# A change to a kernel

A Trainium2 kernel in raw Bass. Each change is traced through the code before it is run; then its result is given, and at the end why.

## The inputs

From the reference program:

~~~python
kernel_name = 'mk_seq_postln_d1_jaxref_r4_95c1f3'
~~~

The reference program's inputs, by name, type and shape:

~~~text
L0_attn_x: float32 [8, 1024, 256]
L0_attn_w_q: float32 [256, 256]
L0_attn_s_q: float32 []
L0_attn_b_q: float32 [256]
L0_attn_w_k: float32 [256, 256]
L0_attn_s_k: float32 []
L0_attn_b_k: float32 [256]
L0_attn_w_v: float32 [256, 256]
L0_attn_s_v: float32 []
L0_attn_b_v: float32 [256]
L0_attn_w_o: float32 [256, 256]
L0_attn_s_o: float32 []
L0_attn_b_o: float32 [256]
L0_ffn_w_gate: float32 [704, 256]
L0_ffn_w_up: float32 [704, 256]
L0_ffn_w_down: float32 [256, 704]
~~~

## The kernel

This version passes the check below. Parts that the changes do not touch are left out, as marked.

~~~python
import itertools
import math
from contextlib import ExitStack
from dataclasses import dataclass
from typing import Callable
import concourse.bass as bass
from concourse import mybir
F32 = mybir.dt.float32
F32R = mybir.dt.float32r
BF16 = mybir.dt.bfloat16
ALU = mybir.AluOpType
ACT = mybir.ActivationFunctionType
AX = mybir.AxisListType
P = 128
BANK = 512
NB, S, H = 8, 1024, 256
T = NB * S
NH, D = 16, 16
I = 704
BLK = 16
HC = H // P
# ... lines 22 to 24 left out
GP = GH // 2
HALF = P // 2
# ... lines 27 to 30 left out
NTILES = T // P
# ... lines 32 to 35 left out
RING = 3
PR = 3
PAIRS = 3
LOADS = 16 * 4 * SLOTS
NGR = NB * NG
READY = NGR - NG - 1
QH = S // BANK
SB = 16
MU = GH * (S // P)
AHEAD = 6
LEAD = 2 * AHEAD
# ... lines 47 to 53 stand in the diff
FLAT = STEP * 4.0 / 3.0
NUDGE = 1.0 - 2.0 ** -22
PRODUCTS = ((0, 0), (0, 1), (1, 0))
PROJECTED = ((0, 0), (1, 0), (0, 1))
MIDS = ((0.25, 0.5), (0.75, 0.5), (1.25, 0.5), (1.75, 0.5), (2.5, 1.0), (3.5, 1.0), (5.0, 2.0))
@dataclass
class Programs:
# ... lines 61 to 65 left out
class At:
    def __init__(self, r, k, unroll):
        self.r, self.k, self.u = r, k, unroll
    def plus(self, d):
        return At(self.r, self.k + d, self.u)
    def lin(self, a, c=0):
        return a * self.k + c if self.r is None else self.r * (a * self.u) + (a * self.k + c)
    def slot(self, n):
        return self.k % n
# ... lines 75 to 89 left out
def wait(eng, sem, n):
    if isinstance(n, int):
        if n > 0:
            eng.wait_ge(sem, n)
    else:
        assert n.min_val > 0
        eng.wait_ge(sem, n)
# ... lines 97 to 107 left out
def max_column(u):
    half, pair, t = max_tile_at(u)
    return (half * GP + pair) * (S // P) + t
class MaximaOut:
    def __init__(self, turned_rows, mrow, turned, parted, arrived):
        self.turned_rows, self.mrow, self.turned, self.parted, self.arrived = turned_rows, mrow, turned, parted, arrived
    def turn(self, nc, dve, negmax, i):
        wait(dve, self.parted, i.lin(2))
        nc.vector.transpose(self.turned_rows[:, :], negmax[:, i.slot(RING)]).then_inc(self.turned, 1)
    def part(self, nc, pool, i):
        pool.wait_ge(self.turned, i.lin(1, 1))
        wait(pool, self.arrived, i.lin(ARRIVED))
# ... lines 120 to 131 left out
def build(nc, x, w_q, s_q, b_q, w_k, s_k, b_k, w_v, s_v, b_v, w_o, s_o, b_o, w_gate, w_up, w_down, out):
    x_tok = x.rearrange("b s h -> (b s) h")
    out_tok = out.rearrange("b s h -> (b s) h")
    qk_dram = nc.dram_tensor("qk_parts", [2, 2, NB, H, S], F32, kind="Internal").ap()
    ctx_dram = nc.dram_tensor("ctx_raw", [NG, P, T], F32, kind="Internal").ap()
    rden_dram = nc.dram_tensor("rden", [NH, T], F32, kind="Internal").ap()
    ready_dram = nc.dram_tensor("ready", [READY, P, 2 * HC * 2 * P], F32, kind="Internal").ap()
    with ExitStack() as ctx:
        sb = lambda name, shape, dt=F32: ctx.enter_context(nc.sbuf_tensor(name, shape, dt))
        sem = lambda name: ctx.enter_context(nc.semaphore(name))
        local = lambda inner: lambda name, shape, dt=F32: inner.enter_context(nc.sbuf_tensor(name, shape, dt))
        ps = ctx.enter_context(nc.psum_tensor("ps", [P, 8, BANK], F32))
        ident = sb("ident", [P, P])
        wT = sb("wT", [P, 2, HC, H])
        s_all = sb("s_all", [P, 4])
# ... lines 147 to 152 left out
        ks = sb("ks", [P, RING, GP, S], F32R)
# ... lines 154 to 165 left out
        pair_in = [sem(f"pair_in{j}") for j in range(PAIRS)]
# ... lines 167 to 177 left out
        with ExitStack() as inner:
            sbi = local(inner)
            vals = sbi("vals", [P, NTILES, NH, DV])
            first = project(nc, sbi, sem, x_tok, (w_q, w_k, w_v, w_o), (s_q, s_k, s_v, s_o), (b_q, b_k, b_v, b_o),
                            (w_gate, w_up, w_down), amax_w, rcp_w, scales_done, qk_dram, vals, ps, ident, wT, s_all, b_col, b_row, numbers, weights_in, qk_consts_in,
                            vo_consts_in, qs, ks, stack_in, negmax, maxima_out, qk_stored, qk_float,
                            v_ready)
        passing = sb("passing", [P, 3, HC, 2 * P])
        pairs = sb("pairs", [P, PAIRS, 3, HC, 2 * P])
# ... lines 187 to 193 left out
        third = feed(nc, sem, room, fq, buffers, x_tok, ctx_dram, rden_dram, out_tok, ps, ident, wT, s_all, b_row,
                     wguT, wd, wdT, wt_psum, wt_ready, wt_split, numbers, sums, craw_ready, craw_stored, rden_ready, rden_stored,
                     ready_dram, pairs, pair_in, passing_stored)
        with ExitStack() as inner:
            second = attend(nc, local(inner), sem, room, qk_dram, vals, ctx_dram, rden_dram, ps, ident,
                            (w_gate, w_up, w_down), amax_w, rcp_w, scales_done, ffn_w_in, wguT, wdT, qs, ks, stack_in,
                            negmax, maxima_out, qk_stored, qk_float, v_ready, wt_ready, wt_split, craw, sums,
                            craw_ready, craw_stored, rden_ready, rden_stored, x_tok, ready_dram, passing, pairs, pair_in, passing_stored, b_row,
                            [fq[:, j * 4 * H:(j + 1) * 4 * H] for j in range(3)], wd, wt_psum, numbers, spare, third)
        with nc.Block() as block:
            @block.sync
            def _(sp):
                first.sync(sp)
                second.sync(sp)
                third.sync(sp, range(TILES_RUN))
            @block.gpsimd
            def _(pool):
                first.gpsimd(pool)
                second.gpsimd(pool)
                third.gpsimd(pool, range(TILES_RUN))
            @block.tensor
            def _(pe):
                first.tensor(pe)
                second.tensor(pe)
                third.tensor(pe, range(FILL, TILES_RUN))
            @block.scalar
            def _(act):
                first.scalar(act)
                second.scalar(act)
                third.scalar(act, range(FILL, TILES_RUN))
            @block.vector
            def _(dve):
                first.vector(dve)
                second.vector(dve)
                third.vector(dve, range(FILL, TILES_RUN))
def project(nc, sb, sem, x_tok, ws, ss, bs, ffn_ws, amax_w, rcp_w, scales_done, qk_dram, vals, ps, ident, wT, s_all, b_col, b_row, numbers, weights_in,
            qk_consts_in, vo_consts_in, qs, ks, stack_in, negmax, maxima_out, qk_stored, qk_float, v_ready):
    C = BANK
# ... lines 232 to 236 left out
    LAST = NTILES - S // P
# ... lines 238 to 247 left out
    stage = sb("stage", [P, 8 * H])
# ... lines 249 to 281 left out
    def staged(job):
        if job == 2:
            return stage[:, 0:HC * I]
        return stage[0:I // 8, :]
# ... lines 286 to 290 left out
    def sync(sp):
# ... lines 292 to 299 left out
        def first_groups(i):
            for group, first in ((0, S // C), (1, TURN - 4)):
# ... lines 302 to 305 left out
                if first <= i.k < first + len(PARTS_Q):
                    for side, stack in enumerate((qs, ks)):
                        load_stack(sp, At(None, group, RING), side, i.k - first, qk_dram, stack, stack_in)
        def stage_weights(job):
            if job is None:
                return
            wait(sp, scales_done, 3 * job)
# ... lines 313 to 316 left out
        for i in chunks():
# ... lines 318 to 321 left out
            for m in range(4):
                sp.wait_ge(qk_split, i.lin(4, m + 1))
                half = qk_dram[m // 2].rearrange("t b (c p) n -> b c p t n", p=P)
                half = half[bass.ds(i.turn(2, 1), 1), m % 2, :, :, i.slot(2) * C:(i.slot(2) + 1) * C]
                sp.dma_start(half.rearrange("b p t n -> (b p) t n"),
                             parts[:, i.slot(2), m].bitcast(F32)).then_inc(qk_stored[i.slot(2)], 16)
    def gpsimd(pool):
# ... lines 329 to 332 left out
        for m in range(2):
            pool.dma_start(s_all[:, m:m + 1], ss[m].partition_broadcast(P)).then_inc(qk_consts_in[m], 16)
            pool.dma_start(b_col[:, m], bs[m].rearrange("(c p) -> p c", p=P),
                           allow_slow_non_contiguous=True).then_inc(qk_consts_in[m], 16)
        for m in range(2, 4):
            pool.dma_start(s_all[:, m:m + 1], ss[m].partition_broadcast(P)).then_inc(vo_consts_in, 16)
# ... lines 339 to 345 left out
        for half in range(2):
            top = half * HALF
            nc.gpsimd.memset(ks[top + P // 4:top + HALF, :, :, :].bitcast(F32), 1.0).then_inc(ones_ready, 1)
# ... lines 349 to 352 left out
    def tensor(pe):
# ... lines 354 to 362 left out
        def transpose_x(i):
            pe.wait_ge(x_in[i.slot(2)], i.turn(2, 16, 16))
            wait(pe, xT_ready, i.lin(1))
# ... lines 366 to 370 left out
        def max_unit(i, k):
# ... lines 372 to 374 left out
            group, t, pair, bank = unit_at(u)
            if u % MU == 0:
                pe.wait_ge(stack_in[group], LOADS)
            wait(pe, max_read, u)
            for half in range(2):
                rows = slice(half * HALF, half * HALF + KR)
                last = nc.tensor.matmul(ps[:, MX + half, :], qs[rows, group, pair, t * P:(t + 1) * P],
                                        ks[rows, group, pair, bank * BANK:(bank + 1) * BANK],
                                        start=True, stop=True)
            last.then_inc(max_psum, 1)
        def queries_and_keys(i, m):
            wait(pe, qk_float, i.lin(4, m - 1))
# ... lines 387 to 395 left out
        def values(i, j):
            if j % 2 == 0:
                wait(pe, v_ready, i.lin(2, j // 2 - 1))
# ... lines 399 to 409 left out
        for i in chunks():
            if i.k == 1:
                weights_by_input(3)
            if 0 < i.k < NCH - 1:
                transpose_x(i.plus(1))
# ... lines 415 to 419 left out
            if i.k == 0:
                queries_and_keys(i, 1)
                transpose_x(i.plus(1))
# ... lines 423 to 441 left out
    def scalar(act):
        def copy_xT(i):
            act.wait_ge(xT_psum, i.lin(1, 1))
            if i.plus(2).ok(NCH):
                load_chunk(act, i.plus(2))
            wait(act, v_psum, i.lin(2, -2))
            nc.scalar.activation(xh[:, i.slot(2)], ps[:, 0:2, :], ACT.Copy).then_inc(xh_ready, 1)
            nc.scalar.activation(xT[:, i.slot(2)], ps[:, 0:2, :], ACT.Copy).then_inc(xT_ready, 1)
        def copy_weights(m):
            act.wait_ge(wT_psum, m + 1)
            dst = wqk[:, 0, m] if m < 2 else wT[:, m - 2]
            nc.scalar.activation(dst, ps[:, w_bank(m), :].rearrange("p (c o) -> p c o", c=HC),
                                 ACT.Copy).then_inc(wT_ready, 1)
        def copy_qk(i, m):
            act.wait_ge(qk_psum, i.lin(4, m + 1))
            wait(act, qk_split, i.lin(4, m - 1))
            nc.scalar.activation(qf[:, m % 2], ps[:, QK + m % 2, :], ACT.Identity,
                                 bias=b_col[:, m // 2, m % 2:m % 2 + 1],
                                 scale=s_all[:, m // 2:m // 2 + 1])
            nc.scalar.activation(parts[:, i.slot(2), m, 0], ps[:, QK + m % 2, :], ACT.Identity,
                                 bias=b_col[:, m // 2, m % 2:m % 2 + 1],
                                 scale=s_all[:, m // 2:m // 2 + 1]).then_inc(qk_float, 1)
        copy_weights(0)
        copy_xT(At(None, 0, 2))
        copy_weights(1)
        copy_weights(2)
        for i in chunks():
            if i.k == 1:
                copy_weights(3)
            if 0 < i.k < NCH - 1:
                copy_xT(i.plus(1))
            wait(act, qk_stored[i.slot(2)], i.turn(2, 64))
            if i.k == 0:
                act.wait_ge(qk_consts_in[0], 32)
            copy_qk(i, 0)
            copy_qk(i, 1)
            if i.k == 0:
                copy_xT(i.plus(1))
                act.wait_ge(qk_consts_in[1], 32)
            copy_qk(i, 2)
            copy_qk(i, 3)
    def vector(dve):
        def take_max(i, k):
            u = units(i)[k]
            if u is not None:
                group, t, pair, bank = unit_at(u)
                dve.wait_ge(max_psum, u + 1)
                both = halfmax[:, group, bank].rearrange("p (a n) -> p a n", a=2)
                nc.vector.tensor_reduce(both[:, :, pair * (S // P) + t:pair * (S // P) + t + 1], ps[:, MX:MX + 2, :],
                                        AX.X, ALU.max, negate=True).then_inc(max_read, 1)
        def whole_max(group, tiles, done):
            whole, first, second = (a.rearrange("p (h t) -> p h t", t=S // P)[:, :, 0:tiles]
                                    for a in (negmax[:, group], halfmax[:, group, 0], halfmax[:, group, 1]))
            dve.wait_ge(max_read, done)
            nc.vector.tensor_tensor(whole, first, second, ALU.min).then_inc(max_whole, 1)
# ... lines 497 to 509 left out
        def weight_scales(job):
# ... lines 511 to 518 left out
            nc.vector.tensor_scalar(amax_w[0:np_, job, 0:nb], amax_w[0:np_, job, 0:nb], 1.0 / 6.0, 1e-12,
                                    ALU.mult, ALU.max).then_inc(scales_done, 1)
            dve.wait_ge(scales_done, 3 * job + 2)
            nc.vector.reciprocal(rcp_w[0:np_, job, 0:nb], amax_w[0:np_, job, 0:nb]).then_inc(scales_done, 1)
        def values(i, n):
            dve.wait_ge(v_psum, i.lin(2, n + 1))
            for j in (2 * n, 2 * n + 1):
                last = nc.vector.scalar_tensor_tensor(
                    out=vals[:, i.k * TJ + j, :, 0:D],
                    in0=ps[:, VV + n, (j % 2) * H:(j % 2 + 1) * H].rearrange("p (h d) -> p h d", d=D),
                    scalar=s_all[:, 2:3], in1=b_row[:, 0].rearrange("p (h d) -> p h d", d=D),
                    op0=ALU.mult, op1=ALU.add)
# ... lines 531 to 534 left out
        for i in chunks():
# ... lines 536 to 539 left out
            if 0 < i.k < NCH - 1:
                split_x(i.plus(1))
# ... lines 542 to 544 left out
            if i.k == 0:
                split_x(i.plus(1))
                dve.wait_ge(vo_consts_in, 64)
                dve.wait_ge(wT_psum, 3)
            if i.k == NTILES // TJ - S // C:
# ... lines 550 to 558 left out
            weight_scales(scale_job(i.plus(-1)))
# ... lines 560 to 585 left out
def load_ready(sp, p, ready_dram, pairs, pair_in):
    sp.dma_start(pairs[:, p % PAIRS, 0:2], ready_dram[p].rearrange("p (a c n) -> p a c n", a=2, c=HC)
                 ).then_inc(pair_in[p % PAIRS], 16)
def pair_loads(p):
    return sum(16 if q < READY else 80 for q in range(p % PAIRS, p + 1, PAIRS))
def load_stack(eng, i, side, j, qk_dram, stack, stack_in):
# ... lines 592 to 594 left out
    for half in range(2):
        src = groups[part, bass.ds(i.lin(1), 1), half].rearrange("x d j n -> (x d) j n")
        at = half * HALF + j * D
        eng.dma_start(stack[at:at + D, n].bitcast(F32), src).then_inc(stack_in[n], 16)
def load_stacks(eng, i, qk_dram, qs, ks, stack_in):
    for side, stack in enumerate((qs, ks)):
        for j in range(len(PARTS_Q)):
            load_stack(eng, i, side, j, qk_dram, stack, stack_in)
def attend(nc, sb, sem, room, qk_dram, vals, ctx_dram, rden_dram, ps, ident, ffn_ws, amax_w, rcp_w,
           scales_done, ffn_w_in, wguT, wdT, qs, ks, stack_in, negmax, maxima_out, qk_stored, qk_float, v_ready, wt_ready, wt_split, craw, sums,
           craw_ready, craw_stored, rden_ready, rden_stored, x_tok, ready_dram, passing, pairs, pair_in, passing_stored, b_row, fq, wd,
# ... lines 606 to 633 left out
    FILL_ACT = {(NGR - 1) * ST + 6: (1, 1), (NGR - 1) * ST + 8: (2, 2), (NGR - 1) * ST + 11: (2, 1)}
# ... lines 635 to 655 left out
    def maxima(i, s):
        if s < ST - AHEAD:
            return i.plus(1), 2 * (s + AHEAD)
        return i.plus(2), 2 * (s - (ST - AHEAD))
    def sync(sp):
        projections_done(sp)
        def store(i, qh):
# ... lines 663 to 666 left out
            if qh == 0:
                wait(sp, rden_stored, i.lin(16 * QH))
            sp.dma_start(sums[:, qh], craw[D:P:AV, qh, :].rearrange("h (s n) -> h s n", s=SB)
                         ).then_inc(craw_stored[qh], 16)
        def load_passing(p):
# ... lines 672 to 675 left out
            wait(sp, passing_stored, 16 * p)
# ... lines 677 to 681 left out
        for i in groups():
            if i.ok(NGR - 2):
                wait(sp, pv_done, i.lin(ST))
                load_stacks(sp, i.plus(2), qk_dram, qs, ks, stack_in)
# ... lines 686 to 689 left out
            if i.plus(-1).ok(NGR):
                store_rden(sp, i.plus(-1), rden_dram, sums, rden_ready, rden_stored)
            if i.plus(-NG - 1).ok(READY):
# ... lines 693 to 695 left out
            if i.plus(-NG).ok(READY):
                load_passing(i.k - NG)
            if i.ok(NGR - 1):
                maxima_out.into_stack(sp, qs, i.plus(1))
            if i.k == NGR - 3:
                sp.wait_ge(passing_stored, 16 * PAIRS)
                for p in range(PAIRS):
                    load_ready(sp, p, ready_dram, pairs, pair_in)
            if i.ok(NGR):
                store(i, 1)
    def tensor(pe):
        def max_due(i, u):
            if u == 0:
                pe.wait_ge(stack_in[i.slot(RING)], i.turn(RING, LOADS, LOADS))
            wait(pe, max_read, item[i.k, u] - 1)
        def max_bank(i, u, bank):
            half, pair, t = max_tile_at(u)
            rows = slice(half * HALF, half * HALF + KR)
            return nc.tensor.matmul(ps[:, MX + 2 * (item[i.k, u] % 2) + bank, :],
                                    qs[rows, i.slot(RING), pair, t * P:(t + 1) * P],
                                    ks[rows, i.slot(RING), pair, bank * BANK:(bank + 1) * BANK],
                                    start=True, stop=True)
        def score_tile(i, s, n):
# ... lines 719 to 721 left out
            wait(pe, prob_ready, i.lin(ST * GH, scores_due(i, s, n)))
# ... lines 723 to 728 left out
            pair, half = divmod(score_order(i, s)[n], 2)
            rows = slice(half * HALF, half * HALF + KM)
            nc.tensor.matmul(ps[:, score_bank(i, s, n), :],
                             ks[rows, slot, pair, kt * P:(kt + 1) * P],
                             qs[rows, slot, pair, qh * BANK:(qh + 1) * BANK],
# ... lines 734 to 744 left out
        def values(i, s, half):
            qh, kt = divmod(s, KT)
            cols = slice(half * BANK // 2, (half + 1) * BANK // 2)
            if half == 0:
                pe.wait_ge(prob_ready, i.lin(ST * GH, (s + 1) * GH))
                if kt == 0:
                    wait(pe, craw_ready, i.lin(QH, qh))
                if i.k == 0 and s == 0:
                    pe.wait_ge(v_ready, 2 * (T // BANK))
            for h in range(GH):
                last = nc.tensor.matmul(ps[h * AV:h * AV + DV, PV, cols],
                                        vals[:, i.k // NG * KT + kt, i.k % NG * GH + h, :],
                                        prob[:, prob_slot(i, s), h, cols], start=kt == 0 and half == 0,
                                        stop=kt == KT - 1 and half == 1)
            if half == 1:
                last.then_inc(pv_done, 1)
        def weights_across(n):
# ... lines 762 to 767 left out
            if piece == 0:
                wait(pe, wt_split, u)
# ... lines 770 to 775 left out
        for i in groups():
            for s in range(ST - 1 if i.k < 0 else 0, ST):
                ahead = (i.plus(1), 0) if s == ST - 1 else (i, s + 1)
# ... lines 779 to 782 left out
                before = (i, s - 1) if s else (i.plus(-1), ST - 1)
                if number(i, s) >= BARE:
                    max_and_scores(None, None, ahead, 2)
                    for half in range(2):
                        values(*before, half)
# ... lines 788 to 799 left out
        for half in range(2):
            values(At(None, NGR - 1, RING), ST - 1, half)
    def scalar(act):
        def exps(i, s, tiles):
            wait(act, pv_done, i.lin(ST, s - (PR - 1)))
            for n in tiles:
                act.wait_ge(score_psum, i.lin(ST * GH, s * GH + n + 1))
                nc.scalar.activation(prob[:, prob_slot(i, s), score_order(i, s)[n], :],
                                     ps[:, score_bank(i, s, n), :],
                                     ACT.Exp, scale=float(D) ** -0.5).then_inc(prob_ready, 1)
        def copy_values(i, qh):
            act.wait_ge(pv_done, i.lin(ST, (qh + 1) * KT))
            wait(act, craw_stored[qh], i.lin(32))
            nc.scalar.activation(craw[:, qh], ps[:, PV, :], ACT.Copy).then_inc(craw_ready, 1)
        for i in groups():
            for s in range(ST):
                j, t = (i.plus(1), 0) if s == ST - 1 else (i, s + 1)
                before, qh = (i, s // KT - 1) if s else (i.plus(-1), QH - 1)
                if j.ok(NGR):
                    exps(j, t, range(0, GH - 1))
                if s % KT == 0 and before.ok(NGR):
                    copy_values(before, qh)
                if j.ok(NGR):
                    exps(j, t, range(GH - 1, GH))
                if number(i, s) == NGR * ST - 1:
                    nc.scalar.activation(spare[:, :], numbers[:, 0:1], ACT.Silu)
                if number(i, s) in FILL_ACT:
                    k, lag = FILL_ACT[number(i, s)]
                    fill.scalar(act, [k], [lag])
        copy_values(At(None, NGR - 1, RING), QH - 1)
    def vector(dve):
# ... lines 831 to 839 left out
        for i in groups():
            if i.k < 0:
                continue
            for s in range(ST):
# ... lines 844 to 846 left out
                if s == 4 and i.plus(-1).ok(NGR):
                    invert_sums(nc, dve, i.plus(-1), sums, craw_stored, rden_ready)
                j, first = maxima(i, s)
                for u in (first, first + 1):
# ... lines 851 to 856 left out
                    if s == ST - AHEAD and u == 0 and i.ok(NGR - 1):
                        dve.wait_ge(max_read, item[i.k + 1, MU - 1] + 1)
                        maxima_out.turn(nc, dve, negmax, i.plus(1))
        fill.vector(dve, range(FILL))
    def gpsimd(pool):
        n = [0]
        group = [1]
        def link(ins):
            n[0] += 1
            ins.then_inc(fq_chain, 1)
            pool.wait_ge(fq_chain, n[0])
            if n[0] % FQ_PER_GROUP == 0:
                next_maxima()
        def pass_pair(p):
            pool.wait_ge(passing_in, 80 * (p + 1))
            nc.gpsimd.tensor_tensor(passing[:, 0], passing[:, 0], passing[:, 2],
                                    ALU.mult).then_inc(passing_ready, 1)
            for j in range(2):
                last = nc.gpsimd.tensor_tensor(passing[:, 1, j], passing[:, 1, j], b_row[:, 1], ALU.add)
# ... lines 876 to 886 left out
        for job, half in itertools.product(range(3), range(2)):
            w, np_, nb = ffn_weight_jobs(wgu, wd)[job]
            nb = nb // 2
            blocks = slice(half * nb, (half + 1) * nb)
# ... lines 891 to 893 left out
            scale = amax_w[0:np_, job, blocks].unsqueeze(2).to_broadcast([np_, nb, BLK])
            link(nc.gpsimd.tensor_tensor(norm, w, rcp, ALU.mult))
            link(nc.gpsimd.tensor_scalar(w, norm, 0.0, 2.0, ALU.is_gt, ALU.mult))
            link(nc.gpsimd.tensor_tensor(norm, norm, norm, ALU.mult))
            for m, (mid, gain) in enumerate(MIDS):
                dst = mag if m == 0 else tmp
                link(nc.gpsimd.tensor_scalar(dst, norm, mid * mid, gain, ALU.is_gt, ALU.mult))
                if m:
                    link(nc.gpsimd.tensor_tensor(mag, mag, tmp, ALU.add))
            link(nc.gpsimd.tensor_tensor(w, w, mag, ALU.mult))
            link(nc.gpsimd.tensor_tensor(w, w, mag, ALU.subtract))
            link(nc.gpsimd.tensor_tensor(w, w, scale, ALU.mult))
        assert n[0] == FQ_STEPS
        while group[0] < NGR:
            next_maxima()
    return Programs(sync, gpsimd, tensor, scalar, vector)
def feed_buffers(sb):
# ... lines 911 to 918 stand in the diff
    xm = sb("xm", [P, H], BF16)
    xqT = sb("xqT", [P, 2, HC, P], F32R)
    blocks = sb("blocks", [P, 2, 3, NBH + NBX])
    hm = sb("hm", [P, 2, I], BF16)
    hg = sb("hg", [P, I])
    hq = sb("hq", [P, I])
    hT = sb("hT", [P, IC, P])
    fin = sb("fin", [P, 2, H])
    return stats, mv, rstd, centre, bend_of_x, bend_of_h, xm, xqT, blocks, hm, hg, hq, hT, fin
def feed(nc, sem, room, first_room, buffers, x_tok, ctx_dram, rden_dram, out_tok, ps, ident, wT, s_all, b_row, wguT, wd, wdT,
         wt_psum, wt_ready, wt_split, numbers, sums, craw_ready, craw_stored, rden_ready, rden_stored,
         ready_dram, pairs, pair_in, passing_stored):
    NT = T // P
    IC = (I + P - 1) // P
    DN, WO, HT, GU = (0, 7), 1, 2, 4
    U = 7
    NBX, NBH = H // BLK, I // BLK
    RDEN_IN, RDEN_OUT = 6, 8
    RAW = 2 * READY
    def takes(room):
        taken = [0]
        def take(*shape):
            at = taken[0]
            taken[0] = at + math.prod(shape)
            part = room[:, at:taken[0]]
# ... lines 944 to 946 left out
    (stats, mv, rstd, centre, bend_of_x, bend_of_h, xm, xqT, blocks, hm, hg, hq, hT, fin) = buffers
# ... lines 948 to 956 left out
    h = take(I)
    hn = take(2, I)
    z = take(2, H)
    names = ("xb_ready ctx_ready wo_psum wo_used mv1_ready rstd1_ready "
             "x1_ready xsum_ready xgrid_ready xq_ready xt_psum xqT_high xqT_ready xn_ready xm_ready xbend_ready hn_ready hm_ready hbend_ready gate_psum up_psum silu_ready h_made "
             "hsum_ready hgrid_ready hq_ready hT_psum hT_ready dn_read dn_psum z_used mv2_ready rstd2_ready fin_ready "
# ... lines 963 to 968 stand in the diff
    def each(ks):
        return (At(None, k, U) for k in ks)
    def sync(sp, ks):
        def load(t):
            p = t.k // 2
            due(sp, "wo_used", t.lin(1, 2 - 2 * PAIRS))
            if p < READY:
                if p == PAIRS:
# ... lines 977 to 979 left out
                load_ready(sp, p, ready_dram, pairs, pair_in)
            else:
                if p == READY:
                    for qh in range(QH):
                        sp.wait_ge(craw_stored[qh], 32 * NGR)
                    sp.wait_ge(rden_stored, 16 * QH * NGR)
                load_raw(sp, p, x_tok, ctx_dram, rden_dram, pairs[:, p % PAIRS], pair_in[p % PAIRS])
        for i in each(ks):
            if i.k == RDEN_OUT:
                store_rden(sp, At(None, NGR - 1, U), rden_dram, sums, rden_ready, rden_stored)
# ... lines 990 to 996 stand in the diff
                             ).then_inc(stored[t.slot(2)], 16)
        for j in range(2):
            sp.wait_ge(stored[j], 16 * (NT // 2))
    def part_of(t, c):
        return slice(0, P) if c < IC - 1 else slice(t.slot(2) * HALF, (t.slot(2) + 1) * HALF)
    def across(t, c):
        if c < IC - 1:
            return slice(0, P), slice(c * P, (c + 1) * P)
        return slice(0, part_of(t, c).stop), slice(I - part_of(t, c).stop, I)
    def tensor(pe, ks, cs=range(HC)):
        def output_projection(t):
            pair, half = t.k // 2, t.k % 2
            if 0 in cs:
                if t.k < RAW:
                    pe.wait_ge(pair_in[pair % PAIRS], pair_loads(pair))
                else:
                    pe.wait_ge(sems["ctx_ready"], t.k - RAW + 1)
                due(pe, "wo_used", t.lin(1))
            for c in cs:
                last = nc.tensor.matmul(ps[:, WO, 0:H], pairs[:, pair % PAIRS, 0, c, half * P:(half + 1) * P], wT[:, 1, c, :],
                                        start=c == 0, stop=c == HC - 1)
            if HC - 1 in cs:
                last.then_inc(sems["wo_psum"], 1)
        def gate_and_up(t):
# ... lines 1021 to 1024 left out
                for n, (a, b) in enumerate(PRODUCTS):
                    for c in range(HC):
                        last = nc.tensor.matmul(ps[:, GU + n0 // BANK, 0:n1 - n0], xqT[:, a, c, :],
                                                wguT[:, b, c, n0:n1], start=n == 0 and c == 0,
                                                stop=n == len(PRODUCTS) - 1 and c == HC - 1)
                if n0 < I <= n1:
                    last.then_inc(sems["gate_psum"], 1)
            last.then_inc(sems["up_psum"], 1)
        def h_by_width(t):
            due(pe, "hq_ready", t.lin(1, 1))
            for c in (4, 5, 0, 1, 2, 3):
                rows, columns = across(t, c)
                last = nc.tensor.transpose(ps[rows, HT + c // 4, (c % 4) * P:(c % 4 + 1) * P],
                                           hq[:, columns], ident[:, :])
                if c in (3, IC - 1):
                    last.then_inc(sems["hT_psum"], 1)
        def wd_across(n):
            pe.wait_ge(wt_ready, 2 * HC + n)
            for c in (2 * n, 2 * n + 1):
                for tile in range(1 if c < IC - 1 else 2):
                    rows, columns = across(At(None, tile, U), c)
                    if tile == 1:
                        pe.wait_ge(craw_ready, QH * NGR)
                    for o in range(HC):
                        last = nc.tensor.transpose(
                            ps[rows, DN[tile], (c % 2) * H + o * P:(c % 2) * H + (o + 1) * P],
                            wd[:, o, columns], ident[:, :])
            last.then_inc(wt_psum, 1)
        def down(t):
            due(pe, "z_used", t.lin(1, -1))
            if t.k == 0:
                pe.wait_ge(wt_ready, 2 * HC + IC // 2)
            for c in (4, 0, 1, 2, 3):
                if c in (4, 0):
                    pe.wait_ge(sems["hT_ready"], t.lin(2, 1 if c == 4 else 2))
                last = nc.tensor.matmul(ps[:, DN[t.slot(2)], 0:H], hT[:, c, :], wdT[:, c, :],
                                        start=c == 4, stop=False)
            last.then_inc(sems["dn_read"], 1)
            if t.slot(2) == 0:
                return
            for tile in (t.plus(-1), t):
                rows = part_of(tile, IC - 1)
                nc.tensor.matmul(ps[:, DN[tile.slot(2)], 0:H], hT[rows, IC - 1, :], wdT[rows, IC - 1, :],
                                 start=False, stop=True).then_inc(sems["dn_psum"], 1)
        def x1_by_width(t):
            due(pe, "xq_ready", t.lin(1, 1))
            due(pe, "xqT_ready", t.lin(1))
            wait(pe, sems["hT_ready"], min(t.lin(2, 1 - 2 * 3), 2 * NT))
            for c in range(HC):
                last = nc.tensor.transpose(x_across[:, c * P:(c + 1) * P], xq[:, c * P:(c + 1) * P],
# ... lines 1075 to 1104 stand in the diff
        def silu(t):
            due(act, "gate_psum", t.lin(1, 1))
            due(act, "h_made", t.lin(1))
            gate = ps[:, GU:GU + 3, :].rearrange("p b n -> p (b n)")[:, 0:I]
            nc.scalar.activation(sg[:, :], gate, ACT.Silu).then_inc(sems["silu_ready"], 1)
        def copy_hT(t):
            act.wait_ge(sems["hT_psum"], t.lin(2, 1))
            due(act, "dn_read", t.lin(1))
            if t.slot(2) == 0:
                due(act, "dn_psum", t.lin(1))
            rows = part_of(t, IC - 1)
            nc.scalar.activation(hT[:, 4, :], ps[:, HT + 1, 0:P], ACT.Copy)
            nc.scalar.activation(hT[rows, 5, :], ps[rows, HT + 1, P:2 * P],
                                 ACT.Copy).then_inc(sems["hT_ready"], 1)
            act.wait_ge(sems["hT_psum"], t.lin(2, 2))
            nc.scalar.activation(hT[:, 0:4, :].rearrange("p c n -> p (c n)"), ps[:, HT, :],
                                 ACT.Copy).then_inc(sems["hT_ready"], 1)
        def bend_x(t):
            due(act, "xn_ready", t.lin(1, 1))
            nc.scalar.activation(bend_of_x[:, :], xn[:, :], ACT.Square,
                                 scale=BEND).then_inc(sems["xbend_ready"], 1)
            due(act, "xbend_ready", t.lin(1, 1))
            due(act, "xgrid_ready", t.lin(1))
            nc.scalar.activation(xm[:, :], bend_of_x[:, :], ACT.Identity,
                                 bias=numbers[:, 3:4]).then_inc(sems["xm_ready"], 1)
        def bend_h(t):
            n = t.slot(2)
            due(act, "hn_ready", t.lin(1, 1))
            nc.scalar.activation(bend_of_h[:, :], hn[:, n], ACT.Square,
                                 scale=BEND).then_inc(sems["hbend_ready"], 1)
# ... lines 1135 to 1138 left out
        def copy_wd(n):
            act.wait_ge(wt_psum, 2 * HC + n + 1)
            whole = min(2, IC - 1 - 2 * n)
            last = nc.scalar.activation(wdT[:, 2 * n:2 * n + whole, :],
                                        ps[:, DN[0], 0:whole * H].rearrange("p (c o) -> p c o", o=H), ACT.Copy)
            for tile in range(0 if whole == 2 else 2):
                rows = part_of(At(None, tile, U), IC - 1)
                last = nc.scalar.activation(wdT[rows, IC - 1, :], ps[rows, DN[tile], H:2 * H], ACT.Copy)
            last.then_inc(wt_ready, 1)
        def copy_xqT(t):
            due(act, "xt_psum", t.lin(1, 1))
            due(act, "up_psum", t.lin(1))
# ... lines 1151 to 1158 stand in the diff
                    copy_wd(i.k - FILL)
    def vector(dve, ks):
        by = lambda a: a.rearrange("p (n e) -> p n e", e=BLK)
        def link(ins):
            grids[0] += 1
            ins.then_inc(sems["grid_chain"], 1)
        def scale(top, scales):
            dve.wait_ge(sems["grid_chain"], grids[0])
            link(nc.vector.scalar_tensor_tensor(out=scales, in0=top, scalar=1.0 / 6.0,
                                                in1=numbers[:, 2:3].to_broadcast([P, top.shape[1]]), op0=ALU.mult,
                                                op1=ALU.max))
        def invert(scales, inverse):
            dve.wait_ge(sems["grid_chain"], grids[0])
            link(nc.vector.reciprocal(inverse, scales))
        class Grid:
            def __init__(self, t, src, blocks, norm, magic):
                self.t, self.src, self.blocks, self.norm, self.magic = t, src, blocks, norm, magic
            def top(self):
                link(nc.vector.tensor_reduce(self.blocks[:, 0], by(self.src), AX.X, ALU.max,
                                             apply_absolute_value=True))
            def divide(self):
                dve.wait_ge(sems["grid_chain"], grids[0])
                n = self.blocks.shape[2]
                return nc.vector.scalar_tensor_tensor(
                    out=by(self.norm), in0=by(self.src), scalar=NUDGE,
                    in1=self.blocks[:, 2].unsqueeze(2).to_broadcast([P, n, BLK]), op0=ALU.mult,
                    op1=ALU.mult)
            def add(self, bent):
                due(dve, bent, self.t.lin(1, 1))
                return nc.vector.tensor_tensor(self.norm, self.norm, self.magic, ALU.add)
        for i in each(ks):
            if i.k == RDEN_IN:
                invert_sums(nc, dve, At(None, NGR - 1, U), sums, craw_stored, rden_ready)
            t1, t2, t3, t4, t7 = (i.plus(-lag) for lag in (1, 2, 3, 4, 7))
            on1, on2, on3, on4, on7 = (t.ok(NT) for t in (t1, t2, t3, t4, t7))
            gx = Grid(t2, x1[:, t2.slot(U)], xs[:, t2.slot(2)], xn[:, :], xm[:, :])
            n4 = t4.slot(2)
            gh = Grid(t4, h[:, :], hs[:, n4], hn[:, n4], hm[:, n4])
            if on4:
                due(dve, "h_made", t4.lin(1, 1))
                due(dve, "hq_ready", t4.lin(1, -1))
                gh.top()
            if on2:
# ... lines 1202 to 1207 stand in the diff
                                        xqT[:, 0].rearrange("p c n -> p (c n)").bitcast(F32),
                                        ALU.subtract).then_inc(sems["xqT_ready"], 1)
            if on2 or on4:
                which = slice(0 if on4 else NBH, NBH + NBX if on2 else NBH)
                tops, scales, inverses = (blocks[:, i.slot(2), n, which] for n in range(3))
                scale(tops, scales)
                invert(scales, inverses)
            if on2:
                gx.divide().then_inc(sems["xn_ready"], 1)
# ... lines 1217 to 1241 stand in the diff
                                        ALU.subtract).then_inc(sems["xgrid_ready"], 1)
            if on7:
                due(dve, "dn_psum", t7.lin(1, 1))
# ... lines 1245 to 1255 stand in the diff
                up = ps[:, GU:GU + 3, :].rearrange("p b n -> p (b n)")[:, I:2 * I]
# ... lines 1257 to 1264 stand in the diff
            link(nc.gpsimd.tensor_tensor(rstd[:, n, 0:1], mv[:, n, 1:2], numbers[:, 0:1], ALU.add))
            nc.gpsimd.tensor_tensor(rstd[:, n, 1:2], rstd[:, n, 0:1], numbers[:, 1:2],
                                    ALU.pow).then_inc(sems[name], 1)
            link.close()
        for i in each(ks):
            if RAW <= i.k < NT:
                pair, half = i.k // 2, i.k % 2
                pool.wait_ge(pair_in[pair % PAIRS], pair_loads(pair))
                raw, rcp = (pairs[:, pair % PAIRS, part, :, half * P:(half + 1) * P] for part in (0, 2))
                nc.gpsimd.tensor_tensor(raw, raw, rcp, ALU.mult).then_inc(sems["ctx_ready"], 1)
                with_b = pairs[:, pair % PAIRS, 1, half]
                nc.gpsimd.tensor_tensor(with_b, with_b, b_row[:, 1], ALU.add).then_inc(sems["xb_ready"], 1)
            t = i.plus(-1)
            if t.ok(NT):
                due(pool, "mv1_ready", t.lin(1, 1))
                due(pool, "x1_ready", t.lin(1))
                power(t, 0, "pow1_chain", "rstd1_ready")
            t = i.plus(-2)
            if t.ok(NT):
                due(pool, "xgrid_ready", t.lin(1, 1))
                due(pool, "xt_psum", t.lin(1))
                nc.gpsimd.tensor_tensor(xq[:, :].rearrange("p (n e) -> p n e", e=BLK),
                                        xg[:, :].rearrange("p (n e) -> p n e", e=BLK),
                                        xs[:, t.slot(2), 1].unsqueeze(2).to_broadcast([P, NBX, BLK]),
                                        ALU.mult).then_inc(sems["xq_ready"], 1)
            t = i.plus(-4)
            if t.ok(NT):
                due(pool, "hsum_ready", t.lin(1, 1))
                nc.gpsimd.tensor_tensor(hg[:, :], hn[:, t.slot(2)], hm[:, t.slot(2)],
                                        ALU.subtract).then_inc(sems["hgrid_ready"], 1)
                due(pool, "hgrid_ready", t.lin(1, 1))
                wait(pool, sems["hT_psum"], t.lin(2))
                nc.gpsimd.tensor_tensor(hq[:, :].rearrange("p (n e) -> p n e", e=BLK),
                                        hg[:, :].rearrange("p (n e) -> p n e", e=BLK),
                                        hs[:, t.slot(2), 1].unsqueeze(2).to_broadcast([P, NBH, BLK]),
                                        ALU.mult).then_inc(sems["hq_ready"], 1)
# ... lines 1301 to 1308 stand in the diff
    import numpy as _np
    import concourse.bacc as _bacc
    from concourse import mybir as _mybir
    from concourse.bass_utils import run_bass_kernel_spmd as _run
    names = ["L0_attn_" + n for n in _INS] + ["L0_ffn_w_gate", "L0_ffn_w_up", "L0_ffn_w_down"]
    nc = _bacc.Bacc("TRN2", target_bir_lowering=False, num_devices=1)
# ... lines 1315 to 1325 left out
~~~

## The check

Each version is built for the chip and then run in the instruction-level simulator with its race detector on. The run must end, and the outputs must be finite and agree with the reference within bounds. A version can fail by a data race, a semaphore race, a deadlock, NaN or inf, wrong values, a read of memory that it has not written, or a refusal by the build. The simulator fills memory that was never written with NaN and refuses most reads of bytes that still belong to an earlier tile.

## Change 1, to the kernel above

~~~diff
--- before.py
+++ after.py
@@ -47,7 +47,7 @@
 BQ = 32
 ARRIVED = 16 * 2 * (P // BQ)
 FILL = 3
-TILES_RUN = NTILES + 8
+TILES_RUN = NTILES + 9
 EPS = 1e-5
 STEP = 2.0 ** 22
 BEND = (STEP / 6.0) ** 0.5
@@ -911,8 +911,8 @@
     IC = (I + P - 1) // P
     NBX, NBH = H // BLK, I // BLK
     stats = sb("stats", [P, 2, 6])
-    mv = sb("mv", [P, 2, 2])
-    rstd = sb("rstd", [P, 2, 2])
+    mv = sb("mv", [P, 3, 2])
+    rstd = sb("rstd", [P, 3, 2])
     centre = sb("centre", [P, 2, 2])
     bend_of_x = sb("bend_of_x", [P, H])
     bend_of_h = sb("bend_of_h", [P, I])
@@ -963,6 +963,7 @@
              "stats1_ready stats2_ready grid_chain pow1_chain pow2_chain shift1_chain shift2_chain").split()
     sems = {name: sem(name) for name in names}
     stored = [sem(f"stored{j}") for j in range(2)]
+    second = lambda t: 1 + t.slot(2)
     x_across = ps[:, HT + 1, H:2 * H]
     def due(eng, name, n):
         wait(eng, sems[name], min(n, NT) if isinstance(n, int) else n)
@@ -990,7 +991,7 @@
             t = i.plus(2 * (PAIRS - 1))
             if i.k % 2 == 0 and i.k > 0 and t.ok(NT):
                 load(t)
-            t = i.plus(-8)
+            t = i.plus(-9)
             if t.ok(NT):
                 due(sp, "fin_ready", t.lin(1, 1))
                 sp.dma_start(out_tok[bass.ds(t.lin(P), P), :], fin[:, t.slot(2)]
@@ -1075,30 +1076,28 @@
                                            ident[:, :])
             last.then_inc(sems["xt_psum"], 1)
         for i in each(ks):
-            order = ((3, x1_by_width), (1, output_projection), (6, down), (3, gate_and_up), (5, h_by_width))
             if i.k == FILL:
                 pe.wait_ge(wt_split, 2 * HC)
-                order = (order[1], order[0]) + order[2:]
-            for lag, stage in order:
+            for lag, stage in ((1, output_projection), (3, x1_by_width), (6, down), (3, gate_and_up), (5, h_by_width)):
                 if lag == 6 and 0 <= i.k - FILL < IC // 2:
                     wd_across(i.k - FILL)
                 if i.plus(-lag).ok(NT):
                     stage(i.plus(-lag))
-    def scalar(act, ks, lags=range(9)):
-        def shift(t, n, chain):
+    def scalar(act, ks, lags=range(10)):
+        def shift(t, n, at, chain):
             link = Chain(act, sems[chain], 2, t)
-            link(nc.scalar.activation(centre[:, n, 0:1], mv[:, n, 0:1], ACT.Copy, scale=-1.0))
-            link(nc.scalar.activation(centre[:, n, 1:2], centre[:, n, 0:1], ACT.Copy, scale=rstd[:, n, 1:2]))
+            link(nc.scalar.activation(centre[:, n, 0:1], mv[:, at, 0:1], ACT.Copy, scale=-1.0))
+            link(nc.scalar.activation(centre[:, n, 1:2], centre[:, n, 0:1], ACT.Copy, scale=rstd[:, at, 1:2]))
             link.close()
         def output(t):
             due(act, "rstd2_ready", t.lin(1, 1))
-            shift(t, 1, "shift2_chain")
+            shift(t, 1, second(t), "shift2_chain")
             wait(act, stored[t.slot(2)], t.turn(2, 16))
             nc.scalar.activation(fin[:, t.slot(2)], z[:, t.slot(2)], ACT.Identity, bias=centre[:, 1, 1:2],
-                                 scale=rstd[:, 1, 1:2]).then_inc(sems["fin_ready"], 1)
+                                 scale=rstd[:, second(t), 1:2]).then_inc(sems["fin_ready"], 1)
         def x1_normal(t):
             due(act, "rstd1_ready", t.lin(1, 1))
-            shift(t, 0, "shift1_chain")
+            shift(t, 0, 0, "shift1_chain")
             due(act, "z_used", t.lin(1, 1 - U))
             nc.scalar.activation(x1[:, t.slot(U)], y[:, :], ACT.Identity, bias=centre[:, 0, 1:2],
                                  scale=rstd[:, 0, 1:2]).then_inc(sems["x1_ready"], 1)
@@ -1151,8 +1150,8 @@
             nc.scalar.activation(xqT[:, 0].rearrange("p c n -> p (c n)"), x_across,
                                  ACT.Copy).then_inc(sems["xqT_high"], 1)
         for i in each(ks):
-            for lag, stage in ((3, copy_xqT), (8, output), (2, bend_x), (4, bend_h), (3, silu), (5, copy_hT),
-                               (1, x1_normal)):
+            for lag, stage in ((3, copy_xqT), (9, output), (2, bend_x), (4, bend_h), (3, silu), (1, x1_normal),
+                               (5, copy_hT)):
                 if lag in lags and i.plus(-lag).ok(NT):
                     stage(i.plus(-lag))
                 if lag == 3 and stage is copy_xqT and 0 <= i.k - FILL < IC // 2:
@@ -1202,6 +1201,17 @@
                 due(dve, "x1_ready", t2.lin(1, 1))
                 due(dve, "xq_ready", t2.lin(1, -1))
                 gx.top()
+            if on1:
+                due(dve, "wo_psum", t1.lin(1, 1))
+                pair, half = t1.k // 2, t1.k % 2
+                if t1.k < RAW:
+                    dve.wait_ge(pair_in[pair % PAIRS], pair_loads(pair))
+                else:
+                    dve.wait_ge(sems["xb_ready"], t1.k - RAW + 1)
+                due(dve, "x1_ready", t1.lin(1))
+                nc.vector.scalar_tensor_tensor(out=y[:, :], in0=ps[:, WO, 0:H], scalar=s_all[:, 3:4],
+                                               in1=pairs[:, pair % PAIRS, 1, half], op0=ALU.mult,
+                                               op1=ALU.add).then_inc(sems["wo_used"], 1)
             if on3:
                 due(dve, "xqT_high", t3.lin(1, 1))
                 nc.vector.tensor_tensor(xqT[:, 1].rearrange("p c n -> p (c n)"), x_across,
@@ -1217,25 +1227,13 @@
             if on4:
                 gh.divide().then_inc(sems["hn_ready"], 1)
             if on1:
-                due(dve, "wo_psum", t1.lin(1, 1))
-                pair, half = t1.k // 2, t1.k % 2
-                if t1.k < RAW:
-                    dve.wait_ge(pair_in[pair % PAIRS], pair_loads(pair))
-                else:
-                    dve.wait_ge(sems["xb_ready"], t1.k - RAW + 1)
-                due(dve, "x1_ready", t1.lin(1))
-                nc.vector.scalar_tensor_tensor(out=y[:, :], in0=ps[:, WO, 0:H], scalar=s_all[:, 3:4],
-                                               in1=pairs[:, pair % PAIRS, 1, half], op0=ALU.mult,
-                                               op1=ALU.add).then_inc(sems["wo_used"], 1)
                 due(dve, "wo_used", t1.lin(1, 1))
                 nc.vector.bn_stats(stats[:, 0], y[:, :]).then_inc(sems["stats1_ready"], 1)
-            if on2:
-                gx.add("xm_ready").then_inc(sems["xsum_ready"], 1)
-            if on1:
                 due(dve, "stats1_ready", t1.lin(1, 1))
                 due(dve, "rstd1_ready", t1.lin(1))
                 nc.vector.bn_aggr(mv[:, 0], stats[:, 0]).then_inc(sems["mv1_ready"], 1)
             if on2:
+                gx.add("xm_ready").then_inc(sems["xsum_ready"], 1)
                 due(dve, "xsum_ready", t2.lin(1, 1))
                 due(dve, "xq_ready", t2.lin(1))
                 nc.vector.tensor_tensor(xg[:, :], xn[:, :], xm[:, :],
@@ -1245,11 +1243,10 @@
                 due(dve, "fin_ready", t7.lin(1, -1))
                 nc.vector.tensor_tensor(z[:, t7.slot(2)], ps[:, DN[t7.slot(2)], 0:H], x1[:, t7.slot(U)],
                                         ALU.add).then_inc(sems["z_used"], 1)
+                due(dve, "z_used", t7.lin(1, 1))
+                nc.vector.bn_stats(stats[:, 1], z[:, t7.slot(2)]).then_inc(sems["stats2_ready"], 1)
             if on4:
                 gh.add("hm_ready").then_inc(sems["hsum_ready"], 1)
-            if on7:
-                due(dve, "z_used", t7.lin(1, 1))
-                nc.vector.bn_stats(stats[:, 1], z[:, t7.slot(2)]).then_inc(sems["stats2_ready"], 1)
             if on3:
                 due(dve, "silu_ready", t3.lin(1, 1))
                 due(dve, "up_psum", t3.lin(1, 1))
@@ -1257,8 +1254,8 @@
                 nc.vector.tensor_tensor(h[:, :], sg[:, :], up, ALU.mult).then_inc(sems["h_made"], 1)
             if on7:
                 due(dve, "stats2_ready", t7.lin(1, 1))
-                due(dve, "fin_ready", t7.lin(1))
-                nc.vector.bn_aggr(mv[:, 1], stats[:, 1]).then_inc(sems["mv2_ready"], 1)
+                due(dve, "fin_ready", t7.lin(1, -1))
+                nc.vector.bn_aggr(mv[:, second(t7)], stats[:, 1]).then_inc(sems["mv2_ready"], 1)
     def gpsimd(pool, ks):
         def power(t, n, chain, name):
             link = Chain(pool, sems[chain], 1, t)
@@ -1301,8 +1298,8 @@
             t = i.plus(-7)
             if t.ok(NT):
                 due(pool, "mv2_ready", t.lin(1, 1))
-                due(pool, "fin_ready", t.lin(1))
-                power(t, 1, "pow2_chain", "rstd2_ready")
+                due(pool, "fin_ready", t.lin(1, -1))
+                power(t, second(t), "pow2_chain", "rstd2_ready")
     return Programs(sync, gpsimd, tensor, scalar, vector)
 _INS = ["x", "w_q", "s_q", "b_q", "w_k", "s_k", "b_k", "w_v", "s_v", "b_v", "w_o", "s_o", "b_o"]
 def kernel(**inputs):
~~~

### Trace

1. The hunks, in order.
- `TILES_RUN` goes from NTILES+8 to NTILES+9.
- `mv` and `rstd` grow from 2 slots to 3, 8 bytes each per partition.
- `second(t) = 1 + t.slot(2)` is added.
- The store in `sync` moves from lag 8 to lag 9.
- The PE order is always output_projection, x1_by_width, down, gate_and_up, h_by_width. The swap at FILL disappears.
- `shift` takes `at`, the mv/rstd slot. `output` uses `second(t)` and moves to lag 9, and `lags=range(10)`. `x1_normal` goes before `copy_hT`.
- On DVE, the y operation (bank WO=1, `wo_used`) moves up after `gx.top`. `bn_stats`/`bn_aggr` of tile t1 go before `gx.add`, and the second `bn_stats` goes directly after z.
- `bn_aggr` and `power` of the second norm wait `fin_ready` at t-1 instead of t.

2. Range. The last tick is NTILES+8, so lag 9 reaches NT-1. `lags=range(10)` contains 9. The final `stored[j] >= 16*(NT//2)` therefore still counts every store. The calls from attention pass explicit lags 1 and 2, so they are not affected.

3. Second-norm slots. Tile 0 uses slot 1, tile 1 slot 2, tile 2 slot 1; slot 0 stays with the first norm. Does tile 2 overwrite `mv[:,1]` while tile 0 is still read? `bn_aggr` waits `fin_ready` >= t7-1 = 1. That increment is on tile 0's `fin` activation, which follows tile 0's shift chain and `rstd2_ready`, so both the Pool read and the ACT reads are complete. Pool's rstd write waits on the same value. For a middle tile 20, `fin_ready` >= 19 covers tile 18. `power(t, second(t), ...)` reads `mv[:, n, 1:2]` and writes `rstd[:, n]` in the same slot that `output` reads. The names agree.

4. z, two slots. Tile t is written at tick t+7 and read by `output` at tick t+9. Tile t+2 is also written at tick t+9, and it waits `fin_ready` >= t+1, meaning output(t) is complete. Can that wait be met? At tick 20, DVE writes z for tile 13 and needs `fin_ready` 12, so output(11), which is ACT's second stage at tick 20. ACT first runs copy_xqT(17), which needs PE's x1_by_width(17) and `up_psum` 17 from tick 19. output(11) needs `rstd2_ready` 12 (Pool, tick 18) and the store of tile 9 (SP, tick 18). Neither needs DVE's z of tick 20, so no cycle arises.

5. SP at tick 20: `load(24)` waits `wo_used` >= 20, tile 19, which DVE makes early in tick 20. The store of tile 11 follows. The load's slot was last used by tiles 18 and 19, so the count is also enough for the WAR. The fin slot is safe: output(t) waits `stored[t.slot(2)]` at 16*(t//2), and only one store per slot is in flight.

6. y moved up. It overwrites what x1_normal(t1-1) reads, and `due(dve, "x1_ready", t1.lin(1))` moved with it. The `pair_in`/`xb_ready` waits moved too. The bn_stats that follows still waits `wo_used` t1+1, which closes the same-engine read-after-write that the Trainium skill (VectorE page) warns about. bn_aggr waits `stats1_ready`. For mv slot 0, Pool's reads are covered by `rstd1_ready` and ACT's reads by the `x1_ready` wait before y.

7. PE order. At tick 20, output_projection(19) waits `wo_used` 19 from DVE tick 19, then x1_by_width(17) waits `xq_ready` 18 from Pool tick 19, `xqT_ready` 17 and `hT_ready` 29. The value 29 is tile 14's first copy, which frees bank 3. DVE's y(19) needs only the first PE stage, so putting it before the xqT subtraction fits the new order. For bank 3, copy_hT(15) runs after h_by_width(15), and x1_by_width(18) waits `hT_ready` 31, its first count. Bank 1 is written again only after `wo_used`. The waits in gate_and_up that keep h_by_width off x_across are left out and unchanged.

8. ACT order. x1_normal(19) now precedes copy_hT(15). It needs `rstd1_ready` 20, hence DVE's bn_aggr of tick 20. Before that, DVE waits `h_made` 16 (tick 19), `x1_ready` 19 (ACT tick 19), `wo_psum` 20, `xqT_high` 18 (ACT's first stage) and its own chain. None needs copy_hT(15). On Pool, power(19) comes after the power of tile 12 from tick 19, whose mv2 is the end of DVE tick 19. ACT's silu(17) needs gate_and_up(17) on PE, behind down(14), which waits `hT_ready` of tile 14 (ACT tick 19) and `z_used` 13 (tile 12, tick 19). No cycle.

9. z(13) waits `dn_psum` 14. Tile 13 is odd, so down(13) at tick 19 gave it. For tile 14 at tick 21, down(15) is PE's third stage at tick 21 and needs only earlier ticks. x1_normal's `z_used` wait, t-6 = 13 for tile 19, is met at tick 20 only by z(12) (tick 19). It needs count 13 = tiles 0..12, so it is met, and x1 slot 19%7=5 held tile 12. That agrees.

10. gx.add later: its `xm_ready` comes from bend_x, which needs xn from gx.divide, still before. xg waits `xsum_ready` and `xq_ready`. bn_stats on z directly after z waits `z_used` t7+1. `stats[:,1]` is overwritten after bn_aggr(t7-1) read it, on the in-order DVE queue, and the `z_used` wait in between is for an instruction issued after that bn_aggr.

11. The fill inside attention. DVE tick 2 now waits `wo_psum` 2 before gx.divide. ACT at last-group step 8 runs bend_x(0), which needs `xn_ready`. So PE's output_projection(1) must be issued without exps that ACT does only after step 8. At that point ACT has finished exps for step 9, so PE can proceed to about step 9 or 10. The placement of the PE fill is in omitted lines. ACT takes x1_normal(1) at step 11, with bn_stats, bn_aggr and power between it and the projection, which suggests an earlier placement. The printed lines show no cycle. After that, DVE issues mv1 for tile 1 before waiting `xm_ready` 1, and ACT's order bend_x(0), x1_normal(1) is compatible with it.

12. Tick 3: PE waits wt_split, then output_projection(2), x1_by_width(0), wd_across(0). It is the same order as before at FILL. Ticks 4 and 5 now use it too, and wd_across still goes before down on banks 0 and 7.

13. `mv` and `rstd` together grow by 16 bytes per partition; the total cannot be formed.

14. Weighing: the riskiest new access is the reuse of `mv`/`rstd` slots with the looser wait, closed by `due(dve, "fin_ready", t7.lin(1, -1))` together with `second(t)`. What remains open is the placement of the fill projection, a possible deadlock. The forecast is a pass.

Verdict before the run: it passes the check (chance of passing: 83 in 100).

### Result

The version passed the check. It also gave the right result on a Trainium2 chip.

## Why change 1 passed

A near version failed with a data race:

~~~text
PsumBankConflict: PSUM bank conflict (core 0): DVE READ(ps) and the earlier PE WRITE(ps) both use PSUM bank 1, partitions 0-31, and nothing orders them: the earlier instruction is PE instruction #8888 and engine DVE is only synchronized with PE instructions through #8886.
Prior Instruction I-16254 :  PE Matmult out=[dt.float32@ps_set+896:[[4096, 128], [1, 128]]] in=[dt.float32@ident_set:[[128, 128], [1, 128]], dt.float32@fq_set+2688:[[3072, 128], [1, 128]]] start_tensor_calc=True stop_tensor_calc=True is_transpose=True tile_size=(128, 128) tile_position=(0, 0)  update:S[xt_psum]++1
[cut]
~~~

From that version to this one (the hunks that bear on the fault; one other is left out):

~~~diff
--- before.py
+++ after.py
@@ -964,6 +964,6 @@
     sems = {name: sem(name) for name in names}
     stored = [sem(f"stored{j}") for j in range(2)]
-    x_across = ps[:, WO, H:2 * H]
     second = lambda t: 1 + t.slot(2)
+    x_across = ps[:, HT + 1, H:2 * H]
     def due(eng, name, n):
         wait(eng, sems[name], min(n, NT) if isinstance(n, int) else n)
@@ -1034,5 +1034,5 @@
         def h_by_width(t):
             due(pe, "hq_ready", t.lin(1, 1))
-            for c in range(IC):
+            for c in (4, 5, 0, 1, 2, 3):
                 rows, columns = across(t, c)
                 last = nc.tensor.transpose(ps[rows, HT + c // 4, (c % 4) * P:(c % 4 + 1) * P],
@@ -1071,4 +1071,5 @@
             due(pe, "xq_ready", t.lin(1, 1))
             due(pe, "xqT_ready", t.lin(1))
+            wait(pe, sems["hT_ready"], min(t.lin(2, 1 - 2 * 3), 2 * NT))
             for c in range(HC):
                 last = nc.tensor.transpose(x_across[:, c * P:(c + 1) * P], xq[:, c * P:(c + 1) * P],
@@ -1109,7 +1110,4 @@
             act.wait_ge(sems["hT_psum"], t.lin(2, 1))
             due(act, "dn_read", t.lin(1))
-            nc.scalar.activation(hT[:, 0:4, :].rearrange("p c n -> p (c n)"), ps[:, HT, :],
-                                 ACT.Copy).then_inc(sems["hT_ready"], 1)
-            act.wait_ge(sems["hT_psum"], t.lin(2, 2))
             if t.slot(2) == 0:
                 due(act, "dn_psum", t.lin(1))
@@ -1117,4 +1115,7 @@
             nc.scalar.activation(hT[:, 4, :], ps[:, HT + 1, 0:P], ACT.Copy)
             nc.scalar.activation(hT[rows, 5, :], ps[rows, HT + 1, P:2 * P],
+                                 ACT.Copy).then_inc(sems["hT_ready"], 1)
+            act.wait_ge(sems["hT_psum"], t.lin(2, 2))
+            nc.scalar.activation(hT[:, 0:4, :].rearrange("p c n -> p (c n)"), ps[:, HT, :],
                                  ACT.Copy).then_inc(sems["hT_ready"], 1)
         def bend_x(t):
~~~

The change makes PE always issue `output_projection` and then `x1_by_width`, and moves DVE's y operation ahead of the xqT subtraction. That operation reads `ps[:, WO, 0:H]`, bank 1, and of PE's semaphores it waits only for `wo_psum`. Transposes issued behind the projection may still be running then. They are harmless because the kernel has `x_across = ps[:, HT + 1, H:2 * H]`, in bank 3.

The near version had `x_across = ps[:, WO, H:2 * H]`. Its PE write at `ps_set+896` is 512 + 384: bank 1, the second transpose, the one that increments `xt_psum`. DVE was synchronized only through #8886, and the write was #8888. The DVE instruction is not named; likely it is the y operation. The columns are disjoint, but the rule, in the message and on the Trainium skill's PSUM page, is bank and 32-partition quadrant, not bytes.

Bank 3 is shared with the h transposes c=4 and c=5. `h_by_width` and `copy_hT` now handle that bank first, so the first `hT_ready` increment of a tile means its bank 3 has been read. `wait(pe, sems["hT_ready"], min(t.lin(2, 1 - 2 * 3), 2 * NT))` uses this: tile 17 waits for 29, the first copy of tile 14. The wait in `gate_and_up` that should keep later h transposes off unread `x_across` is left out.

The trace in hindsight. The forecast was right. Step 7 decided most of it: it places the x transposes in bank 3 and ties `hT_ready` 29 and 31 to tiles 14 and 15. It never asks whether DVE's bank 1 read meets the PE instructions behind the projection; "Bank 1 is written again only after `wo_used`" holds only because of where `x_across` lies.

Step 8 is false in "DVE waits `h_made` 16 (tick 19)": at tick 20 `t4` is 16 and `t4.lin(1, 1)` is 17, still met at tick 19.

Step 7 rests on left-out waits in `gate_and_up`, step 11 on the unseen placement of the fill projection. The pass settles step 11's deadlock doubt.

To carry over. When a reorder lets one engine read a PSUM bank after waiting for a single matmul, check which bank and quadrant the PE instructions issued behind that matmul write, even if their columns are disjoint.
